# A change to a kernel

A Trainium2 kernel in Tile for eight cores. Each change is traced through the code before it is run; then its result is given, and at the end why.

## The inputs

From the reference program:

~~~python
kernel_name = 'mk_audio_tower_d1_tok_aud1d512_r4_9e9fda'
~~~

The reference program's inputs, by name, type and shape, before any split over the cores:

~~~text
x: bfloat16 [64, 5000]
L0_tok_weight: bfloat16 [16, 5000, 128]
L0_tok_bias: bfloat16 [16, 128]
L0_tok_mask: bfloat16 [5000, 128]
L0_ffn_gate_w: bfloat16 [8, 128]
L0_ffn_gate_b: bfloat16 [8]
L0_ffn_sw1: bfloat16 [2, 512, 128]
L0_ffn_sb1: bfloat16 [2, 512]
L0_ffn_sw2: bfloat16 [2, 128, 512]
L0_ffn_sb2: bfloat16 [2, 128]
L0_ffn_rw1: bfloat16 [8, 512, 128]
L0_ffn_rb1: bfloat16 [8, 512]
L0_ffn_rw2: bfloat16 [8, 128, 512]
L0_ffn_rb2: bfloat16 [8, 128]
~~~

## The kernel

This version passes the check below.

~~~python
import ml_dtypes
import numpy as np
import concourse.bass as bass
from concourse import mybir
from concourse.libnrt import PhysicalAddress, get_dma_mask_from_physical, logical_to_physical_core_id
BF = mybir.dt.bfloat16
F32 = mybir.dt.float32
I32 = mybir.dt.int32
U32 = mybir.dt.uint32
ALU = mybir.AluOpType
ACTF = mybir.ActivationFunctionType
GROUPS = [list(range(8))]
NB, NE, NG, ND = 64, 16, 625, 128
PG, JG = 125, 5
PM = 112
BIG = 1e30
def input_shard_spec():
    g = ("core_a", "core_b", "hbm")
    return {
        "x": (None, g),
        "L0_tok_weight": (None, g, None),
        "L0_tok_mask": (g, None),
    }
def _consts():
    a = np.zeros((128, 160), np.float32)
    a[:, :128] = np.eye(128)
    p = np.arange(128)[:, None]
    q = np.arange(32)[None, :]
    a[:, 128:] = np.where((p % 32) // 16 == q // 16, 0.0, BIG)
    b = np.zeros((64, 143), np.float32)
    for r in range(8):
        for i in range(8):
            b[r * 8 + i, 15 + 16 * i] = 1.0
    c = np.zeros((16, 128 + 512 + 128), np.float32)
    for e in range(16):
        c[e, e:128:16] = 1.0
    for k in range(4):
        c[k, 128 + k * 128 : 128 + (k + 1) * 128] = 1.0
    c[:, 640:] = 1.0
    return [m.astype(ml_dtypes.bfloat16) for m in (a, b, c)]
def kernel(tc, ins, outs):
    nc = tc.nc
    out = outs[0]
    x_d, w_d, m_d = ins["x"], ins["L0_tok_weight"], ins["L0_tok_mask"]
    ca_d, cb_d, cc_d = [nc.inline_tensor(m, name=f"kconst{i}") for i, m in enumerate(_consts())]
    with (
        tc.sbuf_pool(name="sb", bufs=1) as sb,
        tc.psum_pool(name="ps", bufs=1) as ps,
    ):
        def st(shape, dt, name):
            return sb.tile(shape, dt, name=name)
        def psA(name):
            return ps.tile([128, 1024], F32, name=name, tag="A", bufs=2)
        def psB(shape, dt, name):
            return ps.tile(shape, dt, name=name, tag="B", bufs=2)
        def psC(shape, dt, name):
            return ps.tile(shape, dt, name=name, tag="C", bufs=2)
        ca = st([128, 160], BF, "ca")
        cb = st([64, 143], BF, "cb")
        cc_ = st([16, 768], BF, "cc_")
        ident = ca[:, 0:128]
        x_s = st([64, NG], BF, "x_s")
        mask = st([PG, JG * 128], BF, "mask")
        wt = [st([PG, 4, JG * 128], BF, f"wt{q}") for q in range(4)]
        wm = [st([PG, 4, JG * 128], BF, f"wm{q}") for q in range(4)]
        part = [st([64, 512], BF, f"part{q}") for q in range(4)]
        got = [st([64, 512], BF, f"got{q}") for q in range(4)]
        fin = st([128, 8, 128], BF, "fin")
        xT = st([PG, JG, 64], BF, "xT")
        w1n = st([128, 10, 512], BF, "w1n")
        w2n = st([128, 10, 512], BF, "w2n")
        w1T = [st([128, 2, 4, 128], BF, f"w1T{i}") for i in range(5)]
        w2T = [st([128, 2, 4, 128], BF, f"w2T{i}") for i in range(5)]
        tokb = st([16, 128], BF, "tokb")
        b1n = st([10, 512], BF, "b1n")
        b1p = st([128, 10, 4], BF, "b1p")
        b1T = st([4, 10, 128], BF, "b1T")
        rb2 = st([1, 1024], BF, "rb2")
        sb2 = st([2, 128], BF, "sb2")
        gb = st([1, 8], BF, "gb")
        gw = st([8, 128], BF, "gw")
        gwT = st([128, 8], BF, "gwT")
        nc.gpsimd.memset(fin[:], 0.0)
        nc.gpsimd.dma_start(out=ca[:], in_=ca_d[:, :])
        nc.gpsimd.dma_start(out=cb[:], in_=cb_d[:, :])
        nc.gpsimd.dma_start(out=cc_[:], in_=cc_d[:, :])
        nc.sync.dma_start(out=x_s[:], in_=x_d[:, :])
        nc.scalar.dma_start(out=mask[0:PM, :], in_=m_d[0 : PM * JG, :].rearrange("(p j) d -> p (j d)", j=JG))
        nc.scalar.dma_start(out=mask[PM:PG, :], in_=m_d[PM * JG : NG, :].rearrange("(p j) d -> p (j d)", j=JG))
        for q in range(4):
            nc.sync.dma_start(
                out=wt[q][0:PM, :, :],
                in_=w_d[4 * q : 4 * q + 4, 0 : PM * JG, :].rearrange("e (p j) d -> p e (j d)", j=JG),
            )
            nc.scalar.dma_start(
                out=wt[q][PM:PG, :, :],
                in_=w_d[4 * q : 4 * q + 4, PM * JG : NG, :].rearrange("e (p j) d -> p e (j d)", j=JG),
            )
        nc.gpsimd.dma_start(out=tokb[:], in_=ins["L0_tok_bias"][:, :])
        nc.gpsimd.dma_start(out=gw[:], in_=ins["L0_ffn_gate_w"][:, :])
        nc.gpsimd.dma_start(out=gb[:], in_=ins["L0_ffn_gate_b"][:].rearrange("(a e) -> a e", a=1))
        nc.gpsimd.dma_start(out=b1n[0:2, :], in_=ins["L0_ffn_sb1"][:, :])
        nc.gpsimd.dma_start(out=b1n[2:10, :], in_=ins["L0_ffn_rb1"][:, :])
        nc.gpsimd.dma_start(out=rb2[:], in_=ins["L0_ffn_rb2"][:, :].rearrange("(a e) d -> a (e d)", a=1))
        nc.gpsimd.dma_start(out=sb2[:], in_=ins["L0_ffn_sb2"][:, :])
        for name, dst in (("w1", w1n), ("w2", w2n)):
            pass
        sw1, rw1, sw2, rw2 = (ins["L0_ffn_" + k] for k in ("sw1", "rw1", "sw2", "rw2"))
        def ld1(i0, i1, src):
            nc.sync.dma_start(
                out=w1n[:, i0:i1, :], in_=src.rearrange("e (p c) d -> p e (c d)", c=4)
            )
        def ld2(i0, i1, src):
            nc.sync.dma_start(out=w2n[:, i0:i1, :], in_=src.rearrange("e d f -> d e f"))
        ld1(0, 2, sw1[0:2, :, :])
        ld2(0, 2, sw2[0:2, :, :])
        for k in range(0, 8, 4):
            ld1(2 + k, 6 + k, rw1[k : k + 4, :, :])
            ld2(2 + k, 6 + k, rw2[k : k + 4, :, :])
        xps = psB([PG, JG, 64], BF, "xps")
        for j in range(JG):
            nc.tensor.transpose(xps[:, j, :], x_s[:, j : NG : JG], ident[0:64, 0:64])
        nc.vector.tensor_copy(xT[:], xps[:])
        h_ps = psB([128, 128], F32, "h_ps")
        nc.tensor.matmul(h_ps[:], cc_[0:16, 0:128], tokb[:], start=True, stop=False)
        with tc.collective(
            replica_groups=GROUPS, shared_outs=[g[:] for g in got] + [fin[:]], sems=5
        ) as cc:
            pp = None
            for q in range(4):
                nc.vector.tensor_tensor(
                    out=wm[q][:],
                    in0=wt[q][:],
                    in1=mask[:].unsqueeze(1).to_broadcast([PG, 4, JG * 128]),
                    op=ALU.mult,
                )
                if q % 2 == 0:
                    pp = psA(f"pp{q}")
                po = pp[0:64, (q % 2) * 512 : (q % 2 + 1) * 512]
                for j in range(JG):
                    nc.tensor.matmul(
                        po, xT[:, j, :], wm[q][:, :, j * 128 : (j + 1) * 128],
                        start=(j == 0), stop=(j == JG - 1),
                    )
                nc.scalar.copy(part[q][:], po)
                inc = cc.remote_dma_broadcast_einops(
                    got[q][:], part[q][:], remote_sem=cc.sems[q],
                    rearrange="R (S b) f -> S (R b) f", sizes=dict(S=8, b=8),
                )
                cc.wait_inc(cc.sems[q], inc, acquire=[got[q][:]])
                for k in range(4):
                    e = 4 * q + k
                    nc.tensor.matmul(
                        h_ps[:], cb[:, 15 - e : 143 - e], got[q][:, k * 128 : (k + 1) * 128],
                        start=False, stop=(e == 15),
                    )
            def stats(src, tag):
                bs = st([128, 6], F32, "bs" + tag)
                mv = st([128, 2], F32, "mv" + tag)
                nc.vector.bn_stats(out=bs[:], in_=src)
                nc.vector.bn_aggr(out=mv[:], in_=bs[:])
                return mv
            def rsqrt(v, n, tag):
                y = st([128, n], F32, "y" + tag)
                u = st([128, n], F32, "u" + tag)
                nc.vector.tensor_scalar(
                    out=y[:].bitcast(I32), in0=v.bitcast(I32), scalar1=-0.5, scalar2=1597463007.0,
                    op0=ALU.mult, op1=ALU.add,
                )
                for _ in range(3):
                    nc.vector.scalar_tensor_tensor(
                        out=u[:], in0=y[:], scalar=-0.5, in1=y[:], op0=ALU.mult, op1=ALU.mult
                    )
                    nc.vector.tensor_tensor(out=u[:], in0=u[:], in1=v, op=ALU.mult)
                    nc.vector.scalar_tensor_tensor(
                        out=y[:], in0=u[:], scalar=1.5, in1=y[:], op0=ALU.add, op1=ALU.mult
                    )
                return y
            mv1 = stats(h_ps[:], "1")
            h = st([128, 128], F32, "h")
            nc.scalar.copy(h[:], h_ps[:])
            v2 = st([128, 2], F32, "v2")
            nc.vector.tensor_scalar(out=v2[:, 0:1], in0=mv1[:, 1:2], scalar1=1e-5, scalar2=None, op0=ALU.add)
            nc.vector.tensor_scalar(out=v2[:, 1:2], in0=mv1[:, 1:2], scalar1=128.0, scalar2=None, op0=ALU.mult)
            y2 = rsqrt(v2[:], 2, "1")
            xl = st([128, 128], BF, "xl")
            nc.vector.tensor_scalar(
                out=xl[:], in0=h_ps[:], scalar1=mv1[:, 0:1], scalar2=y2[:, 0:1],
                op0=ALU.subtract, op1=ALU.mult,
            )
            nrm = st([128, 1], F32, "nrm")
            rn = st([128, 1], F32, "rn")
            nc.vector.tensor_scalar(
                out=nrm[:], in0=v2[:, 1:2], scalar1=y2[:, 1:2], scalar2=y2[:, 0:1],
                op0=ALU.mult, op1=ALU.mult,
            )
            nc.vector.tensor_scalar(out=nrm[:], in0=nrm[:], scalar1=1e-12, scalar2=None, op0=ALU.add)
            nc.vector.reciprocal(out=rn[:], in_=nrm[:])
            xn = st([128, 128], BF, "xn")
            nc.vector.tensor_scalar(out=xn[:], in0=xl[:], scalar1=rn[:], scalar2=None, op0=ALU.mult)
            xnT_ps = psB([128, 128], BF, "xnT_ps")
            nc.tensor.transpose(xnT_ps[:], xn[:], ident)
            xnT = st([128, 128], BF, "xnT")
            nc.vector.tensor_copy(xnT[:], xnT_ps[:])
            s_ps = psB([128, 32], F32, "s_ps")
            for g in range(4):
                sl = slice(32 * g, 32 * g + 32)
                nc.tensor.matmul(
                    s_ps[sl, :], xnT[:, sl], xnT[:, sl], start=True, stop=True, tile_position=(0, 32 * g)
                )
            s2 = st([128, 32], F32, "s2")
            nc.scalar.activation(s2[:], s_ps[:], ACTF.Square)
            ns = st([128, 32], F32, "ns")
            nmx = st([128, 1], F32, "nmx")
            nc.vector.tensor_tensor(out=ns[:], in0=ca[:, 128:160], in1=s2[:], op=ALU.subtract)
            nc.vector.tensor_reduce(out=nmx[:], in_=ns[:], op=ALU.min, axis=mybir.AxisListType.X)
            ew = st([128, 32], BF, "ew")
            rs = st([128, 1], F32, "rs")
            nc.scalar.activation(ew[:], ns[:], ACTF.Exp, bias=nmx[:], scale=-1.0, accum_out=rs[:])
            wT = st([128, 128], BF, "wT")
            nc.gpsimd.memset(wT[:], 0.0)
            for g in range(4):
                sl = slice(32 * g, 32 * g + 32)
                nc.vector.transpose(out=wT[sl, sl], in_=ew[sl, :])
            rr = st([128, 1], F32, "rr")
            nc.vector.reciprocal(out=rr[:], in_=rs[:])
            c_ps = psB([128, 128], F32, "c_ps")
            nc.tensor.matmul(c_ps[:], wT[:], xl[:], start=True, stop=True)
            h2 = st([128, 128], F32, "h2")
            nc.vector.scalar_tensor_tensor(
                out=h2[:], in0=c_ps[:], scalar=rr[:], in1=h[:], op0=ALU.mult, op1=ALU.add
            )
            mv2 = stats(h2[:], "2")
            v3 = st([128, 1], F32, "v3")
            nc.vector.tensor_scalar(out=v3[:], in0=mv2[:, 1:2], scalar1=1e-5, scalar2=None, op0=ALU.add)
            y3 = rsqrt(v3[:], 1, "2")
            t = st([128, 128], BF, "t")
            nc.vector.tensor_scalar(
                out=t[:], in0=h2[:], scalar1=mv2[:, 0:1], scalar2=y3[:], op0=ALU.subtract, op1=ALU.mult
            )
            tT_ps = psB([128, 128], BF, "tT_ps")
            nc.tensor.transpose(tT_ps[:], t[:], ident)
            tT = st([128, 128], BF, "tT")
            nc.vector.tensor_copy(tT[:], tT_ps[:])
            bp_ps = psB([128, 4, 10], BF, "bp_ps")
            for c in range(4):
                nc.tensor.transpose(bp_ps[:, c, :], b1n[:, c:512:4], ident[0:10, 0:10])
            nc.vector.tensor_copy(b1p[:].rearrange("p e c -> p c e"), bp_ps[:])
            for hf in range(2):
                bt_ps = psB([4, 5, 128], BF, "bt_ps")
                for k in range(5):
                    nc.tensor.transpose(bt_ps[:, k, :], b1p[:, hf * 5 + k, :], ident)
                nc.vector.tensor_copy(b1T[:, hf * 5 : hf * 5 + 5, :], bt_ps[:])
            gw_ps = psB([128, 8], BF, "gw_ps")
            nc.tensor.transpose(gw_ps[:], gw[:], ident[0:8, 0:8])
            nc.vector.tensor_copy(gwT[:], gw_ps[:])
            for i in range(5):
                tp = psC([128, 2, 4, 128], BF, "tp1")
                for k in range(2):
                    for c in range(4):
                        nc.tensor.transpose(tp[:, k, c, :], w1n[:, 2 * i + k, c * 128 : (c + 1) * 128], ident)
                nc.scalar.copy(w1T[i][:], tp[:])
                tp = psC([128, 2, 4, 128], BF, "tp2")
                for k in range(2):
                    for c in range(4):
                        nc.tensor.transpose(tp[:, k, c, :], w2n[:, 2 * i + k, c:512:4], ident)
                if i < 3:
                    nc.scalar.copy(w2T[i][:], tp[:])
                else:
                    nc.vector.tensor_copy(w2T[i][:], tp[:])
            ones = cc_[:, 640:768]
            lg_ps = psB([128, 8], F32, "lg_ps")
            nc.tensor.matmul(lg_ps[:], ones[0:1, :], gb[:], start=True, stop=False)
            nc.tensor.matmul(lg_ps[:], tT[:], gwT[:], start=False, stop=True)
            lg = st([128, 8], F32, "lg")
            nc.vector.tensor_copy(lg[:], lg_ps[:])
            top = st([128, 8], F32, "top")
            idx = st([128, 8], U32, "idx")
            nc.vector.max(out=top[:], in_=lg[:])
            nc.vector.max_index(out=idx[:], in_max=top[:], in_values=lg[:])
            idf = st([128, 2], F32, "idf")
            nc.vector.tensor_copy(idf[:], idx[:, 0:2])
            iota = st([128, 8], F32, "iota")
            nc.gpsimd.iota(iota[:], pattern=[[1, 8]], base=0, channel_multiplier=0, allow_small_or_imprecise_dtypes=True)
            hm = st([128, 1], F32, "hm")
            nc.vector.tensor_scalar(out=hm[:], in0=top[:, 0:1], scalar1=-0.5, scalar2=None, op0=ALU.mult)
            th = st([128, 8], F32, "th")
            nc.scalar.activation(th[:], top[:], ACTF.Tanh, bias=hm[:], scale=0.5)
            d1 = st([128, 8], F32, "d1")
            nc.vector.tensor_scalar(out=d1[:], in0=th[:], scalar1=-1.0, scalar2=1.0, op0=ALU.mult, op1=ALU.add)
            nc.vector.reciprocal(out=d1[:], in_=d1[:])
            pe = st([128, 8], F32, "pe")
            nc.vector.tensor_scalar(out=pe[:], in0=d1[:], scalar1=2.0, scalar2=-1.0, op0=ALU.mult, op1=ALU.add)
            se = st([128, 1], F32, "se")
            nc.vector.reduce_sum(out=se[:], in_=pe[:], axis=mybir.AxisListType.X)
            nc.vector.reciprocal(out=se[:], in_=se[:])
            pk = st([128, 2], F32, "pk")
            nc.vector.tensor_scalar(out=pk[:], in0=pe[:, 0:2], scalar1=se[:], scalar2=None, op0=ALU.mult)
            cw0 = st([128, 8], F32, "cw0")
            cw1 = st([128, 8], F32, "cw1")
            cw = st([128, 8], F32, "cw")
            for k, dst in ((0, cw0), (1, cw1)):
                nc.vector.tensor_scalar(
                    out=dst[:], in0=iota[:], scalar1=idf[:, k : k + 1], scalar2=pk[:, k : k + 1],
                    op0=ALU.is_equal, op1=ALU.mult,
                )
            nc.vector.tensor_tensor(out=cw[:], in0=cw0[:], in1=cw1[:], op=ALU.add)
            acc = st([128, 128], F32, "acc")
            res = st([128, 128], BF, "res")
            o_ps = None
            for i in range(5):
                hp = psA(f"hp{i}")
                for k in range(2):
                    e = 2 * i + k
                    nc.tensor.matmul(
                        hp[:, k * 512 : (k + 1) * 512], b1T[:, e, :], cc_[0:4, 128:640], start=True, stop=False
                    )
                    for c in range(4):
                        nc.tensor.matmul(
                            hp[:, k * 512 + c * 128 : k * 512 + (c + 1) * 128], w1T[i][:, k, c, :], tT[:],
                            start=False, stop=(c == 3),
                        )
                hg = sb.tile([128, 2, 4, 128], BF, name="hg", tag="hg", bufs=2)
                nc.scalar.activation(hg[:], hp[:].rearrange("p (k c t) -> p k c t", k=2, c=4), ACTF.Gelu)
                for k in range(2):
                    e = 2 * i + k
                    first = e != 1
                    if first:
                        o_ps = psC([128, 128], F32, "o_ps")
                        if e == 0:
                            nc.tensor.matmul(o_ps[:], ones[0:2, :], sb2[:], start=True, stop=False)
                        else:
                            nc.tensor.matmul(
                                o_ps[:], ones[0:1, :], rb2[:, (e - 2) * 128 : (e - 1) * 128], start=True, stop=False
                            )
                    for c in range(4):
                        nc.tensor.matmul(
                            o_ps[:], hg[:, k, c, :], w2T[i][:, k, c, :], start=False, stop=(c == 3 and e != 0)
                        )
                    if e == 1:
                        nc.vector.tensor_tensor(out=acc[:], in0=o_ps[:], in1=h2[:], op=ALU.add)
                    elif e > 1:
                        dst = res if e == 9 else acc
                        nc.vector.scalar_tensor_tensor(
                            out=dst[:], in0=o_ps[:], scalar=cw[:, e - 2 : e - 1], in1=acc[:],
                            op0=ALU.mult, op1=ALU.add,
                        )
            for arm in tc.SwitchCoreId([mybir.EngineType.Pool], n=256):
                rank = arm.logical % 8
                if rank:
                    node = arm.node_id_4
                    dst = PhysicalAddress.from_phys(
                        logical_to_physical_core_id(arm.logical - rank, node), node_id=node
                    )
                    mask_ = get_dma_mask_from_physical(arm.pa.phys, dst.phys)
                    cc.remote_dma(
                        fin[:, rank, :], res[:], remote_sem=cc.sems[4], pid=dst.pnc,
                        routing_id=dst.rid, dma_engine_mask=mask_,
                    )
                else:
                    node = arm.node_id_4
                    tot = 0
                    for r in range(1, 8):
                        s = logical_to_physical_core_id(arm.logical + r, node)
                        tot += bin(get_dma_mask_from_physical(s, arm.pa.phys)).count("1")
                    cc.wait_inc(cc.sems[4], tot, acquire=[fin[:]])
        outv = out[:, :, :].rearrange("(r b) e d -> (b e) r d", r=8)
        nc.sync.dma_start(out=outv[:, 0, :], in_=res[:])
        nc.scalar.dma_start(out=outv[:, 1:8, :], in_=fin[:, 1:8, :])
~~~

## The check

Each version is built for the chip and then run in the instruction-level simulator with its race detector on. The run must end, and the outputs must be finite and agree with the reference within bounds. A version can fail by a data race, a semaphore race, a deadlock, NaN or inf, wrong values, a read of memory that it has not written, or a refusal by the build. The simulator fills memory that was never written with NaN and refuses most reads of bytes that still belong to an earlier tile. Tile gives a tile its slot at its first write; tiles of one tag take their slots in the order in which the code first writes them, while other ready work may be reordered; a deadlock over slots is found when the kernel is built.

## Change 1, to the kernel above

~~~diff
--- before.py
+++ after.py
@@ -5,38 +5,46 @@
 from concourse.libnrt import PhysicalAddress, get_dma_mask_from_physical, logical_to_physical_core_id
 BF = mybir.dt.bfloat16
 F32 = mybir.dt.float32
-I32 = mybir.dt.int32
 U32 = mybir.dt.uint32
 ALU = mybir.AluOpType
 ACTF = mybir.ActivationFunctionType
+ENG = mybir.EngineType
+AX = mybir.AxisListType
 GROUPS = [list(range(8))]
-NB, NE, NG, ND = 64, 16, 625, 128
+NG = 625
 PG, JG = 125, 5
 PM = 112
 BIG = 1e30
+PIECES = ((0, 4), (4, 4), (8, 4), (12, 2), (14, 2))
 def input_shard_spec():
     g = ("core_a", "core_b", "hbm")
+    q = ("core_b", "hbm")
     return {
         "x": (None, g),
         "L0_tok_weight": (None, g, None),
         "L0_tok_mask": (g, None),
+        "L0_ffn_rw1": ("core_a", q, None),
+        "L0_ffn_rw2": ("core_a", None, q),
+        "L0_ffn_sw1": ("core_a", q, None),
+        "L0_ffn_sw2": ("core_a", None, q),
+        "L0_ffn_rb1": ("core_a", q),
+        "L0_ffn_sb1": ("core_a", q),
     }
 def _consts():
-    a = np.zeros((128, 160), np.float32)
+    a = np.zeros((128, 288), np.float32)
     a[:, :128] = np.eye(128)
     p = np.arange(128)[:, None]
     q = np.arange(32)[None, :]
-    a[:, 128:] = np.where((p % 32) // 16 == q // 16, 0.0, BIG)
-    b = np.zeros((64, 143), np.float32)
+    a[:, 128:160] = np.where((p % 32) // 16 == q // 16, 0.0, BIG)
+    a[:, 160:288] = np.eye(128) - 1.0 / 128
+    b = np.zeros((64, 143 + 8), np.float32)
     for r in range(8):
         for i in range(8):
             b[r * 8 + i, 15 + 16 * i] = 1.0
-    c = np.zeros((16, 128 + 512 + 128), np.float32)
+            b[r * 8 + i, 143 + i] = 1.0
+    c = np.zeros((16, 128), np.float32)
     for e in range(16):
         c[e, e:128:16] = 1.0
-    for k in range(4):
-        c[k, 128 + k * 128 : 128 + (k + 1) * 128] = 1.0
-    c[:, 640:] = 1.0
     return [m.astype(ml_dtypes.bfloat16) for m in (a, b, c)]
 def kernel(tc, ins, outs):
     nc = tc.nc
@@ -46,179 +54,203 @@
     with (
         tc.sbuf_pool(name="sb", bufs=1) as sb,
         tc.psum_pool(name="ps", bufs=1) as ps,
+        tc.manual_schedule(engines={ENG.PE, ENG.Activation, ENG.DVE, ENG.SP, ENG.Pool}),
     ):
         def st(shape, dt, name):
             return sb.tile(shape, dt, name=name)
-        def psA(name):
-            return ps.tile([128, 1024], F32, name=name, tag="A", bufs=2)
+        def psA(shape, dt, name):
+            return ps.tile(shape, dt, name=name, tag="A", bufs=2)
         def psB(shape, dt, name):
-            return ps.tile(shape, dt, name=name, tag="B", bufs=2)
-        def psC(shape, dt, name):
-            return ps.tile(shape, dt, name=name, tag="C", bufs=2)
-        ca = st([128, 160], BF, "ca")
-        cb = st([64, 143], BF, "cb")
-        cc_ = st([16, 768], BF, "cc_")
+            return ps.tile(shape, dt, name=name, tag="B", bufs=4)
+        ca = st([128, 288], BF, "ca")
+        cb = st([64, 151], BF, "cb")
+        cc_ = st([16, 128], BF, "cc_")
         ident = ca[:, 0:128]
+        bigm = ca[:, 128:160]
+        cent = ca[:, 160:288]
         x_s = st([64, NG], BF, "x_s")
         mask = st([PG, JG * 128], BF, "mask")
-        wt = [st([PG, 4, JG * 128], BF, f"wt{q}") for q in range(4)]
-        wm = [st([PG, 4, JG * 128], BF, f"wm{q}") for q in range(4)]
-        part = [st([64, 512], BF, f"part{q}") for q in range(4)]
-        got = [st([64, 512], BF, f"got{q}") for q in range(4)]
+        wt = st([PG, 16, JG * 128], BF, "wt")
+        wm = [st([PG, n, JG * 128], BF, f"wm{i}") for i, (_, n) in enumerate(PIECES)]
+        part = [st([64, n * 128], BF, f"part{i}") for i, (_, n) in enumerate(PIECES)]
+        got = [st([64, n * 128], BF, f"got{i}") for i, (_, n) in enumerate(PIECES)]
         fin = st([128, 8, 128], BF, "fin")
         xT = st([PG, JG, 64], BF, "xT")
-        w1n = st([128, 10, 512], BF, "w1n")
-        w2n = st([128, 10, 512], BF, "w2n")
-        w1T = [st([128, 2, 4, 128], BF, f"w1T{i}") for i in range(5)]
-        w2T = [st([128, 2, 4, 128], BF, f"w2T{i}") for i in range(5)]
+        w1n = st([128, 5, 128], BF, "w1n")
+        w2n = st([128, 5, 128], BF, "w2n")
+        w1c = st([128, 5, 128], BF, "w1c")
+        wsh = st([128, 5, 2, 128], BF, "wsh")
+        wall = [st([128, 8, 2, 128], BF, f"wall{k}") for k in range(5)]
         tokb = st([16, 128], BF, "tokb")
-        b1n = st([10, 512], BF, "b1n")
-        b1p = st([128, 10, 4], BF, "b1p")
-        b1T = st([4, 10, 128], BF, "b1T")
-        rb2 = st([1, 1024], BF, "rb2")
-        sb2 = st([2, 128], BF, "sb2")
-        gb = st([1, 8], BF, "gb")
+        b1n = st([5, 128], BF, "b1n")
+        b2s = st([10, 128], BF, "b2s")
         gw = st([8, 128], BF, "gw")
+        gwc = st([8, 128], BF, "gwc")
+        gb = st([8, 1], BF, "gb")
         gwT = st([128, 8], BF, "gwT")
-        nc.gpsimd.memset(fin[:], 0.0)
-        nc.gpsimd.dma_start(out=ca[:], in_=ca_d[:, :])
-        nc.gpsimd.dma_start(out=cb[:], in_=cb_d[:, :])
-        nc.gpsimd.dma_start(out=cc_[:], in_=cc_d[:, :])
-        nc.sync.dma_start(out=x_s[:], in_=x_d[:, :])
-        nc.scalar.dma_start(out=mask[0:PM, :], in_=m_d[0 : PM * JG, :].rearrange("(p j) d -> p (j d)", j=JG))
-        nc.scalar.dma_start(out=mask[PM:PG, :], in_=m_d[PM * JG : NG, :].rearrange("(p j) d -> p (j d)", j=JG))
-        for q in range(4):
-            nc.sync.dma_start(
-                out=wt[q][0:PM, :, :],
-                in_=w_d[4 * q : 4 * q + 4, 0 : PM * JG, :].rearrange("e (p j) d -> p e (j d)", j=JG),
-            )
+        wT = st([128, 128], BF, "wT")
+        t = st([128, 128], BF, "t")
+        eps = st([128, 1], F32, "eps")
+        iota = st([128, 8], F32, "iota")
+        cwe = st([128, 10], BF, "cwe")
+        with tc.collective(
+            replica_groups=GROUPS,
+            shared_outs=[g[:] for g in got] + [w[:] for w in wall] + [fin[:]],
+            sems=11,
+        ) as cc:
+            nc.sync.dma_start(out=mask[0:PM, :], in_=m_d[0 : PM * JG, :].rearrange("(p j) d -> p (j d)", j=JG))
+            nc.scalar.dma_start(out=x_s[:], in_=x_d[:, :])
             nc.scalar.dma_start(
-                out=wt[q][PM:PG, :, :],
-                in_=w_d[4 * q : 4 * q + 4, PM * JG : NG, :].rearrange("e (p j) d -> p e (j d)", j=JG),
-            )
-        nc.gpsimd.dma_start(out=tokb[:], in_=ins["L0_tok_bias"][:, :])
-        nc.gpsimd.dma_start(out=gw[:], in_=ins["L0_ffn_gate_w"][:, :])
-        nc.gpsimd.dma_start(out=gb[:], in_=ins["L0_ffn_gate_b"][:].rearrange("(a e) -> a e", a=1))
-        nc.gpsimd.dma_start(out=b1n[0:2, :], in_=ins["L0_ffn_sb1"][:, :])
-        nc.gpsimd.dma_start(out=b1n[2:10, :], in_=ins["L0_ffn_rb1"][:, :])
-        nc.gpsimd.dma_start(out=rb2[:], in_=ins["L0_ffn_rb2"][:, :].rearrange("(a e) d -> a (e d)", a=1))
-        nc.gpsimd.dma_start(out=sb2[:], in_=ins["L0_ffn_sb2"][:, :])
-        for name, dst in (("w1", w1n), ("w2", w2n)):
-            pass
-        sw1, rw1, sw2, rw2 = (ins["L0_ffn_" + k] for k in ("sw1", "rw1", "sw2", "rw2"))
-        def ld1(i0, i1, src):
-            nc.sync.dma_start(
-                out=w1n[:, i0:i1, :], in_=src.rearrange("e (p c) d -> p e (c d)", c=4)
-            )
-        def ld2(i0, i1, src):
-            nc.sync.dma_start(out=w2n[:, i0:i1, :], in_=src.rearrange("e d f -> d e f"))
-        ld1(0, 2, sw1[0:2, :, :])
-        ld2(0, 2, sw2[0:2, :, :])
-        for k in range(0, 8, 4):
-            ld1(2 + k, 6 + k, rw1[k : k + 4, :, :])
-            ld2(2 + k, 6 + k, rw2[k : k + 4, :, :])
-        xps = psB([PG, JG, 64], BF, "xps")
-        for j in range(JG):
-            nc.tensor.transpose(xps[:, j, :], x_s[:, j : NG : JG], ident[0:64, 0:64])
-        nc.vector.tensor_copy(xT[:], xps[:])
-        h_ps = psB([128, 128], F32, "h_ps")
-        nc.tensor.matmul(h_ps[:], cc_[0:16, 0:128], tokb[:], start=True, stop=False)
-        with tc.collective(
-            replica_groups=GROUPS, shared_outs=[g[:] for g in got] + [fin[:]], sems=5
-        ) as cc:
-            pp = None
-            for q in range(4):
+                out=mask[PM:PG, :], in_=m_d[PM * JG : NG, :].rearrange("(p j) d -> p (j d)", j=JG)
+            )
+            nc.scalar.dma_start(
+                out=wt[PM:PG, :, :], in_=w_d[:, PM * JG : NG, :].rearrange("e (p j) d -> p e (j d)", j=JG)
+            )
+            for e0, n in PIECES:
+                nc.sync.dma_start(
+                    out=wt[0:PM, e0 : e0 + n, :],
+                    in_=w_d[e0 : e0 + n, 0 : PM * JG, :].rearrange("e (p j) d -> p e (j d)", j=JG),
+                )
+            nc.sync.dma_start(out=w2n[:, 0:4, :], in_=ins["L0_ffn_rw2"].rearrange("e d f -> d e f"))
+            nc.sync.dma_start(out=w1n[:, 0:4, :], in_=ins["L0_ffn_rw1"].rearrange("e f d -> f e d"))
+            nc.sync.dma_start(out=w2n[:, 4:5, :], in_=ins["L0_ffn_sw2"].rearrange("e d f -> d e f"))
+            nc.sync.dma_start(out=w1n[:, 4:5, :], in_=ins["L0_ffn_sw1"].rearrange("e f d -> f e d"))
+            nc.gpsimd.dma_start(out=ca[:], in_=ca_d[:, :])
+            nc.gpsimd.dma_start(out=cb[:], in_=cb_d[:, :])
+            nc.gpsimd.dma_start(out=cc_[:], in_=cc_d[:, :])
+            nc.gpsimd.dma_start(out=tokb[:], in_=ins["L0_tok_bias"][:, :])
+            nc.gpsimd.dma_start(out=b1n[0:4, :], in_=ins["L0_ffn_rb1"][:, :])
+            nc.gpsimd.dma_start(out=b1n[4:5, :], in_=ins["L0_ffn_sb1"][:, :])
+            nc.gpsimd.dma_start(out=gw[:], in_=ins["L0_ffn_gate_w"][:, :])
+            nc.gpsimd.dma_start(out=gb[:], in_=ins["L0_ffn_gate_b"][:].rearrange("(e a) -> e a", a=1))
+            nc.gpsimd.dma_start(out=b2s[0:8, :], in_=ins["L0_ffn_rb2"][:, :])
+            nc.gpsimd.dma_start(out=b2s[8:10, :], in_=ins["L0_ffn_sb2"][:, :])
+            nc.gpsimd.memset(wT[:], 0.0)
+            nc.gpsimd.memset(t[:, 127:128], 1.0)
+            nc.gpsimd.memset(eps[:], 1e-5)
+            nc.gpsimd.memset(cwe[:, 8:10], 1.0)
+            nc.gpsimd.iota(
+                iota[:], pattern=[[1, 8]], base=0, channel_multiplier=0, allow_small_or_imprecise_dtypes=True
+            )
+            xps = psB([PG, JG, 64], BF, "xps")
+            for j in range(JG):
+                nc.tensor.transpose(xps[:, j, :], x_s[:, j : NG : JG], ident[0:64, 0:64])
+            nc.vector.tensor_copy(xT[:], xps[:])
+            h_ps = psB([128, 128], F32, "h_ps")
+            hT_ps = psB([128, 128], F32, "hT_ps")
+            nc.tensor.matmul(h_ps[:], cc_[:], tokb[:], start=True, stop=False)
+            nc.tensor.matmul(hT_ps[:], tokb[:], cc_[:], start=True, stop=True)
+            incs = {}
+            def gate_prep():
+                nc.vector.tensor_scalar(
+                    out=gwc[:], in0=gw[:], scalar1=gw[:, 127:128], scalar2=None, op0=ALU.subtract
+                )
+                nc.vector.tensor_copy(gwc[:, 127:128], gb[:])
+                gp = psB([128, 16], BF, "gp")
+                nc.tensor.transpose(gp[:, 0:8], gwc[:], ident[0:8, 0:8])
+                nc.tensor.transpose(gp[:, 8:13], b1n[:], ident[0:5, 0:5])
+                nc.vector.tensor_copy(gwT[:], gp[:, 0:8])
+                nc.vector.tensor_copy(w1c[:, :, 127:128], gp[:, 8:13].unsqueeze(2))
+            def produce(i):
+                e0, n = PIECES[i]
                 nc.vector.tensor_tensor(
-                    out=wm[q][:],
-                    in0=wt[q][:],
-                    in1=mask[:].unsqueeze(1).to_broadcast([PG, 4, JG * 128]),
+                    out=wm[i][:],
+                    in0=wt[:, e0 : e0 + n, :],
+                    in1=mask[:].unsqueeze(1).to_broadcast([PG, n, JG * 128]),
                     op=ALU.mult,
                 )
-                if q % 2 == 0:
-                    pp = psA(f"pp{q}")
-                po = pp[0:64, (q % 2) * 512 : (q % 2 + 1) * 512]
+                po = psA([64, n * 128], F32, f"po{i}")
                 for j in range(JG):
                     nc.tensor.matmul(
-                        po, xT[:, j, :], wm[q][:, :, j * 128 : (j + 1) * 128],
+                        po[:], xT[:, j, :], wm[i][:, :, j * 128 : (j + 1) * 128],
                         start=(j == 0), stop=(j == JG - 1),
                     )
-                nc.scalar.copy(part[q][:], po)
-                inc = cc.remote_dma_broadcast_einops(
-                    got[q][:], part[q][:], remote_sem=cc.sems[q],
+                nc.scalar.copy(part[i][:], po[:])
+                incs[i] = cc.remote_dma_broadcast_einops(
+                    got[i][:], part[i][:], remote_sem=cc.sems[i],
                     rearrange="R (S b) f -> S (R b) f", sizes=dict(S=8, b=8),
                 )
-                cc.wait_inc(cc.sems[q], inc, acquire=[got[q][:]])
-                for k in range(4):
-                    e = 4 * q + k
+            def consume(i):
+                e0, n = PIECES[i]
+                cc.wait_inc(cc.sems[i], incs[i], acquire=[got[i][:]])
+                for k in range(n):
+                    e = e0 + k
+                    g = got[i][:, k * 128 : (k + 1) * 128]
                     nc.tensor.matmul(
-                        h_ps[:], cb[:, 15 - e : 143 - e], got[q][:, k * 128 : (k + 1) * 128],
-                        start=False, stop=(e == 15),
-                    )
-            def stats(src, tag):
-                bs = st([128, 6], F32, "bs" + tag)
-                mv = st([128, 2], F32, "mv" + tag)
-                nc.vector.bn_stats(out=bs[:], in_=src)
-                nc.vector.bn_aggr(out=mv[:], in_=bs[:])
-                return mv
-            def rsqrt(v, n, tag):
-                y = st([128, n], F32, "y" + tag)
-                u = st([128, n], F32, "u" + tag)
-                nc.vector.tensor_scalar(
-                    out=y[:].bitcast(I32), in0=v.bitcast(I32), scalar1=-0.5, scalar2=1597463007.0,
-                    op0=ALU.mult, op1=ALU.add,
-                )
-                for _ in range(3):
-                    nc.vector.scalar_tensor_tensor(
-                        out=u[:], in0=y[:], scalar=-0.5, in1=y[:], op0=ALU.mult, op1=ALU.mult
-                    )
-                    nc.vector.tensor_tensor(out=u[:], in0=u[:], in1=v, op=ALU.mult)
-                    nc.vector.scalar_tensor_tensor(
-                        out=y[:], in0=u[:], scalar=1.5, in1=y[:], op0=ALU.add, op1=ALU.mult
-                    )
-                return y
-            mv1 = stats(h_ps[:], "1")
+                        hT_ps[:, e:128:16], g, cb[:, 143:151], start=False, stop=True, skip_group_check=True
+                    )
+                    nc.tensor.matmul(h_ps[:], cb[:, 15 - e : 143 - e], g, start=False, stop=(e == 15))
+            produce(0)
+            gate_prep()
+            produce(1)
+            consume(0)
+            produce(2)
+            consume(1)
+            produce(3)
+            consume(2)
+            produce(4)
+            consume(3)
+            nc.vector.tensor_tensor(
+                out=w1c[:, :, 0:127], in0=w1n[:, :, 0:127],
+                in1=w1n[:, :, 127:128].to_broadcast([128, 5, 127]), op=ALU.subtract,
+            )
+            wp2 = psA([128, 5, 128], BF, "wp2")
+            for k in range(5):
+                nc.tensor.transpose(wp2[:, k, :], w2n[:, k, :], ident)
+            nc.scalar.copy(wsh[:, :, 1, :], wp2[:])
+            wp1 = psA([128, 5, 128], BF, "wp1")
+            for k in range(5):
+                nc.tensor.transpose(wp1[:, k, :], w1c[:, k, :], ident)
+            consume(4)
+            bs1 = st([128, 6], F32, "bs1")
+            mv1 = st([128, 2], F32, "mv1")
+            hT = st([128, 128], BF, "hT")
+            nc.scalar.copy(hT[:], hT_ps[:])
+            nc.vector.bn_stats(out=bs1[:], in_=h_ps[:])
+            nc.vector.bn_aggr(out=mv1[:], in_=bs1[:])
             h = st([128, 128], F32, "h")
             nc.scalar.copy(h[:], h_ps[:])
-            v2 = st([128, 2], F32, "v2")
-            nc.vector.tensor_scalar(out=v2[:, 0:1], in0=mv1[:, 1:2], scalar1=1e-5, scalar2=None, op0=ALU.add)
-            nc.vector.tensor_scalar(out=v2[:, 1:2], in0=mv1[:, 1:2], scalar1=128.0, scalar2=None, op0=ALU.mult)
-            y2 = rsqrt(v2[:], 2, "1")
-            xl = st([128, 128], BF, "xl")
-            nc.vector.tensor_scalar(
-                out=xl[:], in0=h_ps[:], scalar1=mv1[:, 0:1], scalar2=y2[:, 0:1],
-                op0=ALU.subtract, op1=ALU.mult,
-            )
-            nrm = st([128, 1], F32, "nrm")
-            rn = st([128, 1], F32, "rn")
-            nc.vector.tensor_scalar(
-                out=nrm[:], in0=v2[:, 1:2], scalar1=y2[:, 1:2], scalar2=y2[:, 0:1],
-                op0=ALU.mult, op1=ALU.mult,
-            )
-            nc.vector.tensor_scalar(out=nrm[:], in0=nrm[:], scalar1=1e-12, scalar2=None, op0=ALU.add)
-            nc.vector.reciprocal(out=rn[:], in_=nrm[:])
-            xn = st([128, 128], BF, "xn")
-            nc.vector.tensor_scalar(out=xn[:], in0=xl[:], scalar1=rn[:], scalar2=None, op0=ALU.mult)
-            xnT_ps = psB([128, 128], BF, "xnT_ps")
-            nc.tensor.transpose(xnT_ps[:], xn[:], ident)
-            xnT = st([128, 128], BF, "xnT")
-            nc.vector.tensor_copy(xnT[:], xnT_ps[:])
-            s_ps = psB([128, 32], F32, "s_ps")
+            pq = st([128, 2], F32, "pq")
+            nc.scalar.activation(pq[:, 0:1], mv1[:, 1:2], ACTF.Sqrt, bias=eps[:])
+            nc.scalar.activation(pq[:, 1:2], mv1[:, 1:2], ACTF.Sqrt, scale=128.0)
+            nc.vector.tensor_copy(wsh[:, :, 0, :], wp1[:])
+            hC_ps = psB([128, 128], F32, "hC_ps")
+            nc.tensor.matmul(hC_ps[:], cent, hT[:], start=True, stop=True)
+            hC = st([128, 128], BF, "hC")
+            nc.vector.tensor_copy(hC[:], hC_ps[:])
+            for k in range(5):
+                incs[5 + k] = cc.remote_dma_broadcast_einops(
+                    wall[k][:].rearrange("p r a d -> p r (a d)"), wsh[:, k, :, :].rearrange("p a d -> p (a d)"),
+                    remote_sem=cc.sems[5 + k], repeat="R p f -> S p R f",
+                )
+            G = psB([128, 32], F32, "G")
             for g in range(4):
                 sl = slice(32 * g, 32 * g + 32)
-                nc.tensor.matmul(
-                    s_ps[sl, :], xnT[:, sl], xnT[:, sl], start=True, stop=True, tile_position=(0, 32 * g)
-                )
+                nc.tensor.matmul(G[sl, :], hC[:, sl], hC[:, sl], start=True, stop=True, tile_position=(0, 32 * g))
+            nc.vector.scalar_tensor_tensor(
+                out=pq[:, 1:2], in0=pq[:, 0:1], scalar=1e-12, in1=pq[:, 1:2], op0=ALU.mult, op1=ALU.add
+            )
+            rq = st([128, 2], F32, "rq")
+            nc.vector.reciprocal(out=rq[:], in_=pq[:])
+            rrow = st([128, 32], F32, "rrow")
+            nc.vector.transpose(out=rrow[:], in_=rq[:, 1:2].to_broadcast([128, 32]))
+            P = st([128, 32], F32, "P")
+            nc.vector.scalar_tensor_tensor(
+                out=P[:], in0=G[:], scalar=rq[:, 1:2], in1=rrow[:], op0=ALU.mult, op1=ALU.mult
+            )
             s2 = st([128, 32], F32, "s2")
-            nc.scalar.activation(s2[:], s_ps[:], ACTF.Square)
+            nc.vector.tensor_tensor(out=s2[:], in0=P[:], in1=P[:], op=ALU.mult)
             ns = st([128, 32], F32, "ns")
             nmx = st([128, 1], F32, "nmx")
-            nc.vector.tensor_tensor(out=ns[:], in0=ca[:, 128:160], in1=s2[:], op=ALU.subtract)
-            nc.vector.tensor_reduce(out=nmx[:], in_=ns[:], op=ALU.min, axis=mybir.AxisListType.X)
+            nc.vector.tensor_tensor(out=ns[:], in0=bigm, in1=s2[:], op=ALU.subtract)
+            nc.vector.tensor_reduce(out=nmx[:], in_=ns[:], op=ALU.min, axis=AX.X)
             ew = st([128, 32], BF, "ew")
             rs = st([128, 1], F32, "rs")
             nc.scalar.activation(ew[:], ns[:], ACTF.Exp, bias=nmx[:], scale=-1.0, accum_out=rs[:])
-            wT = st([128, 128], BF, "wT")
-            nc.gpsimd.memset(wT[:], 0.0)
+            xl = st([128, 128], BF, "xl")
+            nc.vector.tensor_scalar(
+                out=xl[:], in0=h[:], scalar1=mv1[:, 0:1], scalar2=rq[:, 0:1], op0=ALU.subtract, op1=ALU.mult
+            )
             for g in range(4):
                 sl = slice(32 * g, 32 * g + 32)
                 nc.vector.transpose(out=wT[sl, sl], in_=ew[sl, :])
@@ -230,140 +262,126 @@
             nc.vector.scalar_tensor_tensor(
                 out=h2[:], in0=c_ps[:], scalar=rr[:], in1=h[:], op0=ALU.mult, op1=ALU.add
             )
-            mv2 = stats(h2[:], "2")
-            v3 = st([128, 1], F32, "v3")
-            nc.vector.tensor_scalar(out=v3[:], in0=mv2[:, 1:2], scalar1=1e-5, scalar2=None, op0=ALU.add)
-            y3 = rsqrt(v3[:], 1, "2")
-            t = st([128, 128], BF, "t")
+            bs2 = st([128, 6], F32, "bs2")
+            mv2 = st([128, 2], F32, "mv2")
+            nc.vector.bn_stats(out=bs2[:], in_=h2[:])
+            nc.vector.bn_aggr(out=mv2[:], in_=bs2[:])
+            sd = st([128, 1], F32, "sd")
+            nc.scalar.activation(sd[:], mv2[:, 1:2], ACTF.Sqrt, bias=eps[:])
+            r2 = st([128, 1], F32, "r2")
+            nc.vector.reciprocal(out=r2[:], in_=sd[:])
             nc.vector.tensor_scalar(
-                out=t[:], in0=h2[:], scalar1=mv2[:, 0:1], scalar2=y3[:], op0=ALU.subtract, op1=ALU.mult
+                out=t[:, 0:127], in0=h2[:, 0:127], scalar1=mv2[:, 0:1], scalar2=r2[:],
+                op0=ALU.subtract, op1=ALU.mult,
             )
             tT_ps = psB([128, 128], BF, "tT_ps")
             nc.tensor.transpose(tT_ps[:], t[:], ident)
             tT = st([128, 128], BF, "tT")
             nc.vector.tensor_copy(tT[:], tT_ps[:])
-            bp_ps = psB([128, 4, 10], BF, "bp_ps")
-            for c in range(4):
-                nc.tensor.transpose(bp_ps[:, c, :], b1n[:, c:512:4], ident[0:10, 0:10])
-            nc.vector.tensor_copy(b1p[:].rearrange("p e c -> p c e"), bp_ps[:])
-            for hf in range(2):
-                bt_ps = psB([4, 5, 128], BF, "bt_ps")
-                for k in range(5):
-                    nc.tensor.transpose(bt_ps[:, k, :], b1p[:, hf * 5 + k, :], ident)
-                nc.vector.tensor_copy(b1T[:, hf * 5 : hf * 5 + 5, :], bt_ps[:])
-            gw_ps = psB([128, 8], BF, "gw_ps")
-            nc.tensor.transpose(gw_ps[:], gw[:], ident[0:8, 0:8])
-            nc.vector.tensor_copy(gwT[:], gw_ps[:])
-            for i in range(5):
-                tp = psC([128, 2, 4, 128], BF, "tp1")
-                for k in range(2):
-                    for c in range(4):
-                        nc.tensor.transpose(tp[:, k, c, :], w1n[:, 2 * i + k, c * 128 : (c + 1) * 128], ident)
-                nc.scalar.copy(w1T[i][:], tp[:])
-                tp = psC([128, 2, 4, 128], BF, "tp2")
-                for k in range(2):
-                    for c in range(4):
-                        nc.tensor.transpose(tp[:, k, c, :], w2n[:, 2 * i + k, c:512:4], ident)
-                if i < 3:
-                    nc.scalar.copy(w2T[i][:], tp[:])
-                else:
-                    nc.vector.tensor_copy(w2T[i][:], tp[:])
-            ones = cc_[:, 640:768]
             lg_ps = psB([128, 8], F32, "lg_ps")
-            nc.tensor.matmul(lg_ps[:], ones[0:1, :], gb[:], start=True, stop=False)
-            nc.tensor.matmul(lg_ps[:], tT[:], gwT[:], start=False, stop=True)
-            lg = st([128, 8], F32, "lg")
-            nc.vector.tensor_copy(lg[:], lg_ps[:])
+            nc.tensor.matmul(lg_ps[:], tT[:], gwT[:], start=True, stop=True)
             top = st([128, 8], F32, "top")
             idx = st([128, 8], U32, "idx")
-            nc.vector.max(out=top[:], in_=lg[:])
-            nc.vector.max_index(out=idx[:], in_max=top[:], in_values=lg[:])
             idf = st([128, 2], F32, "idf")
-            nc.vector.tensor_copy(idf[:], idx[:, 0:2])
-            iota = st([128, 8], F32, "iota")
-            nc.gpsimd.iota(iota[:], pattern=[[1, 8]], base=0, channel_multiplier=0, allow_small_or_imprecise_dtypes=True)
             hm = st([128, 1], F32, "hm")
-            nc.vector.tensor_scalar(out=hm[:], in0=top[:, 0:1], scalar1=-0.5, scalar2=None, op0=ALU.mult)
+            lg = st([128, 8], F32, "lg")
             th = st([128, 8], F32, "th")
-            nc.scalar.activation(th[:], top[:], ACTF.Tanh, bias=hm[:], scale=0.5)
-            d1 = st([128, 8], F32, "d1")
-            nc.vector.tensor_scalar(out=d1[:], in0=th[:], scalar1=-1.0, scalar2=1.0, op0=ALU.mult, op1=ALU.add)
-            nc.vector.reciprocal(out=d1[:], in_=d1[:])
-            pe = st([128, 8], F32, "pe")
-            nc.vector.tensor_scalar(out=pe[:], in0=d1[:], scalar1=2.0, scalar2=-1.0, op0=ALU.mult, op1=ALU.add)
-            se = st([128, 1], F32, "se")
-            nc.vector.reduce_sum(out=se[:], in_=pe[:], axis=mybir.AxisListType.X)
-            nc.vector.reciprocal(out=se[:], in_=se[:])
-            pk = st([128, 2], F32, "pk")
-            nc.vector.tensor_scalar(out=pk[:], in0=pe[:, 0:2], scalar1=se[:], scalar2=None, op0=ALU.mult)
-            cw0 = st([128, 8], F32, "cw0")
-            cw1 = st([128, 8], F32, "cw1")
             cw = st([128, 8], F32, "cw")
-            for k, dst in ((0, cw0), (1, cw1)):
-                nc.vector.tensor_scalar(
-                    out=dst[:], in0=iota[:], scalar1=idf[:, k : k + 1], scalar2=pk[:, k : k + 1],
-                    op0=ALU.is_equal, op1=ALU.mult,
-                )
-            nc.vector.tensor_tensor(out=cw[:], in0=cw0[:], in1=cw1[:], op=ALU.add)
+            def gate_a():
+                nc.vector.tensor_copy(lg[:], lg_ps[:])
+                nc.vector.max(out=top[:], in_=lg[:])
+                nc.vector.tensor_scalar(out=hm[:], in0=top[:, 0:1], scalar1=-0.5, scalar2=None, op0=ALU.mult)
+                nc.vector.max_index(out=idx[:], in_max=top[:], in_values=lg[:])
+                nc.vector.tensor_copy(idf[:], idx[:, 0:2])
+            def gate_b():
+                d1 = st([128, 8], F32, "d1")
+                pe = st([128, 8], F32, "pe")
+                se = st([128, 1], F32, "se")
+                pk = st([128, 2], F32, "pk")
+                cw0 = st([128, 8], F32, "cw0")
+                cw1 = st([128, 8], F32, "cw1")
+                nc.vector.tensor_scalar(out=d1[:], in0=th[:], scalar1=-1.0, scalar2=1.0, op0=ALU.mult, op1=ALU.add)
+                nc.vector.reciprocal(out=d1[:], in_=d1[:])
+                nc.vector.tensor_scalar(out=pe[:], in0=d1[:], scalar1=2.0, scalar2=-1.0, op0=ALU.mult, op1=ALU.add)
+                nc.vector.reduce_sum(out=se[:], in_=pe[:], axis=AX.X)
+                nc.vector.reciprocal(out=se[:], in_=se[:])
+                nc.vector.tensor_scalar(out=pk[:], in0=pe[:, 0:2], scalar1=se[:], scalar2=None, op0=ALU.mult)
+                for k, dst in ((0, cw0), (1, cw1)):
+                    nc.vector.tensor_scalar(
+                        out=dst[:], in0=iota[:], scalar1=idf[:, k : k + 1], scalar2=pk[:, k : k + 1],
+                        op0=ALU.is_equal, op1=ALU.mult,
+                    )
+                nc.vector.tensor_tensor(out=cw[:], in0=cw0[:], in1=cw1[:], op=ALU.add)
+                nc.vector.tensor_copy(cwe[:, 0:8], cw[:])
+            gate_a()
             acc = st([128, 128], F32, "acc")
             res = st([128, 128], BF, "res")
-            o_ps = None
-            for i in range(5):
-                hp = psA(f"hp{i}")
-                for k in range(2):
-                    e = 2 * i + k
-                    nc.tensor.matmul(
-                        hp[:, k * 512 : (k + 1) * 512], b1T[:, e, :], cc_[0:4, 128:640], start=True, stop=False
-                    )
-                    for c in range(4):
-                        nc.tensor.matmul(
-                            hp[:, k * 512 + c * 128 : k * 512 + (c + 1) * 128], w1T[i][:, k, c, :], tT[:],
-                            start=False, stop=(c == 3),
+            hgs = {}
+            def mm1(k):
+                cc.wait_inc(cc.sems[5 + k], incs[5 + k], acquire=[wall[k][:]])
+                hp = psA([128, 8, 128], F32, f"hp{k}")
+                for r in range(8):
+                    nc.tensor.matmul(hp[:, r, :], wall[k][:, r, 0, :], tT[:], start=True, stop=True)
+                hg = sb.tile([128, 8, 128], BF, name="hg", tag="hg", bufs=2)
+                nc.scalar.activation(hg[:], hp[:], ACTF.Gelu)
+                if k == 0:
+                    nc.scalar.activation(th[:], top[:], ACTF.Tanh, bias=hm[:], scale=0.5)
+                hgs[k] = hg
+            def mm2(k):
+                hg = hgs.pop(k)
+                if k < 4:
+                    o = psB([128, 2, 128], F32, f"o{k}")
+                    for a in range(2):
+                        for c in range(4):
+                            nc.tensor.matmul(
+                                o[:, a, :], hg[:, 4 * a + c, :], wall[k][:, 4 * a + c, 1, :],
+                                start=(c == 0), stop=(c == 3),
+                            )
+                    for a in range(2):
+                        e = 4 * a + k
+                        nc.vector.scalar_tensor_tensor(
+                            out=acc[:], in0=o[:, a, :], scalar=cw[:, e : e + 1],
+                            in1=(h2 if (k, a) == (0, 0) else acc)[:], op0=ALU.mult, op1=ALU.add,
                         )
-                hg = sb.tile([128, 2, 4, 128], BF, name="hg", tag="hg", bufs=2)
-                nc.scalar.activation(hg[:], hp[:].rearrange("p (k c t) -> p k c t", k=2, c=4), ACTF.Gelu)
-                for k in range(2):
-                    e = 2 * i + k
-                    first = e != 1
-                    if first:
-                        o_ps = psC([128, 128], F32, "o_ps")
-                        if e == 0:
-                            nc.tensor.matmul(o_ps[:], ones[0:2, :], sb2[:], start=True, stop=False)
-                        else:
-                            nc.tensor.matmul(
-                                o_ps[:], ones[0:1, :], rb2[:, (e - 2) * 128 : (e - 1) * 128], start=True, stop=False
-                            )
-                    for c in range(4):
-                        nc.tensor.matmul(
-                            o_ps[:], hg[:, k, c, :], w2T[i][:, k, c, :], start=False, stop=(c == 3 and e != 0)
-                        )
-                    if e == 1:
-                        nc.vector.tensor_tensor(out=acc[:], in0=o_ps[:], in1=h2[:], op=ALU.add)
-                    elif e > 1:
-                        dst = res if e == 9 else acc
-                        nc.vector.scalar_tensor_tensor(
-                            out=dst[:], in0=o_ps[:], scalar=cw[:, e - 2 : e - 1], in1=acc[:],
-                            op0=ALU.mult, op1=ALU.add,
-                        )
-            for arm in tc.SwitchCoreId([mybir.EngineType.Pool], n=256):
+                else:
+                    for r in range(8):
+                        nc.tensor.matmul(osh[:], hg[:, r, :], wall[k][:, r, 1, :], start=False, stop=(r == 7))
+                    nc.vector.tensor_tensor(out=res[:], in0=osh[:], in1=acc[:], op=ALU.add)
+            mm1(0)
+            gate_b()
+            mm1(1)
+            mm2(0)
+            mm1(2)
+            mm2(1)
+            cT_ps = psB([10, 128], BF, "cT_ps")
+            nc.tensor.transpose(cT_ps[:], cwe[:], ident)
+            cT = st([10, 128], BF, "cT")
+            nc.vector.tensor_copy(cT[:], cT_ps[:])
+            mm1(3)
+            osh = psB([128, 128], F32, "osh")
+            nc.tensor.matmul(osh[:], cT[:], b2s[:], start=True, stop=False)
+            mm2(2)
+            mm1(4)
+            mm2(3)
+            mm2(4)
+            for arm in tc.SwitchCoreId([ENG.Pool], n=256):
                 rank = arm.logical % 8
+                node = arm.node_id_4
                 if rank:
-                    node = arm.node_id_4
                     dst = PhysicalAddress.from_phys(
                         logical_to_physical_core_id(arm.logical - rank, node), node_id=node
                     )
                     mask_ = get_dma_mask_from_physical(arm.pa.phys, dst.phys)
                     cc.remote_dma(
-                        fin[:, rank, :], res[:], remote_sem=cc.sems[4], pid=dst.pnc,
+                        fin[:, rank, :], res[:], remote_sem=cc.sems[10], pid=dst.pnc,
                         routing_id=dst.rid, dma_engine_mask=mask_,
                     )
                 else:
-                    node = arm.node_id_4
                     tot = 0
                     for r in range(1, 8):
                         s = logical_to_physical_core_id(arm.logical + r, node)
                         tot += bin(get_dma_mask_from_physical(s, arm.pa.phys)).count("1")
-                    cc.wait_inc(cc.sems[4], tot, acquire=[fin[:]])
+                    cc.wait_inc(cc.sems[10], tot, acquire=[fin[:]])
         outv = out[:, :, :].rearrange("(r b) e d -> (b e) r d", r=8)
         nc.sync.dma_start(out=outv[:, 0, :], in_=res[:])
         nc.scalar.dma_start(out=outv[:, 1:8, :], in_=fin[:, 1:8, :])
~~~

### Trace

1. The diff, in order.
   - Constants: `ca` becomes [128,288] with a centring matrix, `cb` gains columns 143:151, and `cc_` shrinks to [16,128].
   - Shard spec: the FFN weights and first biases are now split over cores.
   - `tc.manual_schedule` covers five engines. PSUM tags become A (bufs 2) and B (bufs 4); C goes.
   - Five `PIECES` replace four quarters. `sems=11`. `wall` is new, and `fin` loses its memset.
   - Loads are rewritten. `hT_ps`, `gate_prep`, `produce` and `consume` are new.
   - LayerNorm uses ACT Sqrt, and the attention scores come from `hC`, `G` and `rrow`.
   - Biases ride in column 127 of `t`, `w1c` and `gwc`.
   - The FFN becomes `mm1`/`mm2` with `hg` bufs 2. The final gather uses `sems[10]`.

2. PSUM space. The largest A tile is `hp` [128,8,128] F32, 4096 bytes or two banks; two slots make four banks. The largest B tile is `o` [128,2,128] F32, 1024 bytes padded to one bank; four slots make four. The total of eight fits exactly. `po` with n=4 is 64 x 512 F32, one bank per matmul.

3. Can B deadlock under program order? First writes run xps, h_ps, hT_ps, gp, hC_ps, G, c_ps, tT_ps, lg_ps, o0, o1, cT_ps, osh, o2, o3. If the slots went in strict rotation, these would be slots 0,1,2,3,0,1,2,3,0,1,2,3,0,1,2. `G` would then need the slot of `h_ps`, freed by `bn_stats(... in_=h_ps[:])` and `nc.scalar.copy(h[:], h_ps[:])`, neither of which needs `G`. `osh` would need the slot of `lg_ps`, freed in `gate_a`. `osh` then stays live while o2 and o3 use the slots freed by the DVE additions of `mm2(0)` and `mm2(1)`, all earlier in program order. No cycle follows.

4. Tag A: po0..po4, wp2, wp1, hp0..hp4 alternate. wp1 takes po4's slot, freed by the copy to `part[4]`. hp0 takes wp2's, freed by `nc.scalar.copy(wsh[:, :, 1, :], wp2[:])`. hp1 takes wp1's, freed by the DVE copy to `wsh`. hp4 waits for Gelu 2. For `hg`, trip 2 needs `mm2(0)`, issued before `mm1(2)`; trip 4 needs `mm2(2)`, issued before `mm1(4)`. Both hold.

5. Accumulation in `hT_ps`. `matmul(hT_ps[:], tokb[:], cc_[:], start=True, stop=True)` sets the bits on all 128 columns. Each piece then adds eight columns, `hT_ps[:, e:128:16]`, with `start=False`. For e=0 these are 0,16,...,112; for e=15 they are 15,...,127. The PSUM page of the Trainium skill says a matmul without the first flag adds where the bit is set. `h_ps` has its own bank, so neither group's start clears the other. Operand shapes are [64,128] and [64,8], giving [128,8].

6. In `o`, half a=1 starts in the bank of half a=0. That start clears the bits, not the data, and half 0 has already had its c=3 matmul; TensorE matmuls complete in program order. In `hp`, each r is a single start/stop matmul. `osh` starts with K=10 from `cT` and `b2s`, and eight matmuls of `mm2(4)` add to it with no other start in its bank.

7. Semaphores: pieces use 0..4, weights 5..9, the gather 10, so eleven suffice. Each `incs[i]` is stored before its wait. Sends 0 and 1 precede wait 0; send 2 follows wait 0, whose senders need nothing from piece 2. All five weight sends precede `mm1(0)`. No circular wait between cores appears. Every `got` and `wall` tile is written once, so no reuse race exists.

8. Bias folding. `t[:, 0:127]` is normalised and `memset(t[:, 127:128], 1.0)` supplies the one. Because a normalised row sums to zero, subtracting column 127 from the weights drops that term, and column 127 carries the bias. `w1c[:, :, 127:128]` is written in `gate_prep` and 0:127 before `wp1`, so both parts precede the transposes. `gp[:, 8:13]` has odd count 5; the extra half-word lands in column 13, inside the 16 allocated and unread. Its start at byte 16 is word-aligned.

9. Scores. `hC` is the centred transpose; 127/128 and -1/128 are exact in bf16. `pq[:, 1:2]` becomes sqrt(128 var)+1e-12 sd, the old norm times sd, so `G` times both reciprocals equals the old product. `rrow` transposes a broadcast of `rq` within each 32-block, giving the value of column j. All SBUF operand pairs start at partition 0. The scalar `gw[:, 127:128]` is bf16; the Trainium skill's VectorE page says such a scalar is read at its own dtype. It does not say whether a 4-byte 32x32 transpose is allowed.

10. Expert mapping. The `rw1` shard has four experts (core_a) by 128 rows; `hg[:, 4*a+c, :]` meets `wall[k][:, 4*a+c, 1, :]` from the same sender, with weight `e = 4*a+k`. This requires rank//4 to be core_a. The lines that set that order are not printed, but it agrees with the tuple's order. Shared experts sum over all r, so order is irrelevant there.

11. Removed block: `nc.gpsimd.memset(fin[:], 0.0)`. On rank 0, seven remote writes fill slots 1..7 and `cc.wait_inc(cc.sems[10], tot, acquire=[fin[:]])` orders the read; slot 0 is not read. On ranks 1..7 the last DMA still reads `fin[:, 1:8, :]`, now never written locally. Is this fatal? Those bytes reach only those cores' `outv[:, 1:8, :]`, and no compute reads them. In the passing code the same places got zeros, which cannot match the reference, so comparison must rest on rank 0. Unwritten memory is filled with NaN; whether finiteness is asked of the other cores' outputs is not printed. The suspicion stays open.

12. `bn_stats` and the ACT copy touch the bank of `h_ps`; Tile orders a same-bank pair of engines. `acc` begins from `h2` at (0,0) and is then reused. `cwe[:, 8:10]` is set before the DVE writes 0:8. `th` is written by ACT after Gelu 0 and read in `gate_b`; `hm` precedes both.

13. Weighing: slots, semaphores and arithmetic all close. The riskiest new access is the read of `fin` on ranks 1..7, which would show as NaN if those outputs count; on rank 0 the `wait_inc` on `cc.sems[10]` closes it. Since those outputs already differed from the reference, a pass is the likelier forecast, with moderate confidence.

Verdict before the run: it passes the check (chance of passing: 60 in 100).

### Result

The version read memory that it had not written, or went out of bounds.

~~~text
concourse.bass_interp.WorkerFailure: Worker process crashed during simulation: 2 (exit code 1), 3 (exit code 1), 4 (exit code 1), 5 (exit code 1), 6 (exit code 1), 7 (exit code 1), 8 (exit code 1)
Worker 2 raised RuntimeError: Attempt to read data for sbuf tensor fin_123 (id: 27) accessed memory that's uninitialized
(The other workers' errors are in this exception's `raised`, and on stderr.)
~~~

## Trying a fix

Step 11 found this fault: `fin_123` is `fin`, and the crashed workers 2 to 8 are likely ranks 1 to 7. The removed `nc.gpsimd.memset(fin[:], 0.0)` must return ahead of the collective, so that no remote write can meet it.

~~~diff
--- before.py
+++ after.py
@@ -94,4 +94,5 @@
         iota = st([128, 8], F32, "iota")
         cwe = st([128, 10], BF, "cwe")
+        nc.gpsimd.memset(fin[:], 0.0)
         with tc.collective(
             replica_groups=GROUPS,
~~~

Every core now writes all of `fin` before the collective, as in the passing version, so the final DMA reads zeros on ranks 1 to 7 and the arrived slices on rank 0. No space is added. The memset could race with remote writes into rank 0 only if entry to the collective did not order it, and the passing version relied on that order. Wrong values on rank 0 could still have been hidden by the crash. Chance of passing: 88 in 100.

The patched version passed the check.

The pass confirms that unwritten `fin` was the one fault the check met; the patched version was not run on a chip. The patch cures it by restoring one removed line. "Must return ahead" is too strong: a memset of `fin[:, 1:8, :]` alone covers the read, and the `if rank:` arm, where no remote write arrives, is another place, untested. The match of workers to ranks is marked likely.

## Why change 1 failed

The stated check decides the case: a DMA's read of SBUF memory that the version has not written fails, whoever uses the result. Before the change `nc.gpsimd.memset(fin[:], 0.0)` gave every core defined bytes. The `cc.wait_inc` in the rank 0 arm only declares a count; it writes no byte of `fin`.

On a chip the DMA would likely copy stale bytes to the same unused outputs (not run), so only the checker objects.

The trace in hindsight. Step 11 reached the right lines and then misjudged them. It asked whether "finiteness is asked of the other cores' outputs". That was the wrong question: the check names the read itself as a failure. "No compute reads them" does not help, because the DMA's `in_=fin[:, 1:8, :]` is a read. The printed check and the absence of any other writer of `fin` on those ranks already decided it, on every schedule.

Step 13 then ranked this certain fault as something that matters only "if those outputs count".

Step 7 is loose only in its wording: `cc.wait_inc` holds no engine by default, and later accesses to `got[i]` wait. Send 2 comes after wait 0 because the matmuls of `consume(0)`, which read `got[0]`, stand before those of `produce(2)` in the code. Its finding of no circular wait stands, and the patched version ran to the end. Step 5 says that each piece adds eight columns to `hT_ps`; each matmul, one per `e`, does, so a piece adds eight times `n`. The trace named no other fault, and the run showed none.

To carry over. When a change removes an initialising memset, list every later read of that buffer on every rank, DMA reads included, and name a writer for each; a buffer filled by remote writes on one rank may be unwritten on the others.
